# A change to a kernel

A Trainium2 kernel in Tile. Each change is traced through the code before it is run; then its result is given, and at the end why.

## The inputs

From the reference program:

~~~python
kernel_name = 'mk_sandwich_d1_jaxref_r8_cf1b76'
~~~

The reference program's inputs, by name, type and shape:

~~~text
L0_attn_x: float32 [16, 256, 256]
L0_attn_W_Q: float32 [16, 256, 128]
L0_attn_W_K: float32 [16, 256, 128]
L0_attn_W_V: float32 [16, 256, 128]
L0_attn_W_O: float32 [16, 128, 256]
L0_attn_b_Q: float32 [16, 128]
L0_attn_b_K: float32 [16, 128]
L0_attn_b_V: float32 [16, 128]
L0_attn_b_O: float32 [256]
L0_ffn_gate_W_packed: int32 [2048, 128]
L0_ffn_gate_scales: float32 [2048, 8]
L0_ffn_up_W_packed: int32 [2048, 128]
L0_ffn_up_scales: float32 [2048, 8]
L0_ffn_down_W_packed: int32 [256, 1024]
L0_ffn_down_scales: float32 [256, 64]
~~~

## The kernel

This version passes the check below.

~~~python
import math
from collections import deque
from contextlib import ExitStack
import concourse.bass as bass
import concourse.tile as tile
from concourse import mybir
from concourse._compat import with_exitstack
from concourse.masks import make_identity
F32 = mybir.dt.float32
F32R = mybir.dt.float32r
I32 = mybir.dt.int32
AF = mybir.ActivationFunctionType
ALU = mybir.AluOpType
B, S, D, H, E, FF = 16, 256, 256, 16, 128, 2048
P = 128
NT = B * S
TB = 512
NBLK = NT // TB
NG = 8
BIG = 1.0e30
EPS = 1e-5
@with_exitstack
def kernel_body(
    ctx: ExitStack,
    tc: tile.TileContext,
    x: bass.AP,
    wq: bass.AP,
    wk: bass.AP,
    wv: bass.AP,
    wo: bass.AP,
    bq: bass.AP,
    bk: bass.AP,
    bv: bass.AP,
    bo: bass.AP,
    gp: bass.AP,
    gs: bass.AP,
    up: bass.AP,
    us: bass.AP,
    dp: bass.AP,
    ds: bass.AP,
    out: bass.AP,
):
    nc = tc.nc
    qscale = -1.0 / math.sqrt(E)
    const = ctx.enter_context(tc.tile_pool(name="const", bufs=1))
    res = ctx.enter_context(tc.tile_pool(name="res", bufs=1))
    wp = ctx.enter_context(tc.tile_pool(name="w", bufs=2))
    work = ctx.enter_context(tc.tile_pool(name="work", bufs=2))
    small = ctx.enter_context(tc.tile_pool(name="small", bufs=4))
    dram = ctx.enter_context(tc.tile_pool(name="dram", bufs=1, space=bass.MemoryType.DRAM))
    ps = ctx.enter_context(tc.tile_pool(name="ps", bufs=1, space=bass.MemoryType.PSUM))
    def f(ap):
        return ap.bitcast(F32)
    ident = const.tile([P, P], F32, name="ident")
    make_identity(nc, ident)
    mask = const.tile([P, 2 * P], F32, name="mask")
    nc.gpsimd.memset(mask, 0.0)
    nc.gpsimd.affine_select(
        out=mask[:, P:], in_=mask[:, P:], pattern=[[-1, P]],
        compare_op=ALU.is_ge, fill=BIG, base=0, channel_multiplier=1,
    )
    mhalf = const.tile([P, 4], F32, name="mhalf")
    nc.gpsimd.memset(mhalf, -0.5)
    bqk = const.tile([P, 3, H], F32, name="bqk")
    nc.sync.dma_start(bqk[:, 0, :], bq)
    nc.sync.dma_start(bqk[:, 1, :], bk)
    nc.sync.dma_start(bqk[:, 2, :], bv)
    bqs = const.tile([P, H], F32, name="bqs")
    nc.vector.tensor_scalar_mul(bqs, bqk[:, 0, :], qscale)
    bob = const.tile([P, D], F32, name="bob")
    nc.sync.dma_start(bob, bo.unsqueeze(0).to_broadcast([P, D]))
    x1d = dram.tile([NT, D], F32, name="x1d")
    xT = {}
    xT2 = set()
    acc = {}
    urgent, idle = deque(), deque()
    turn = [0]
    def step(jobs):
        while jobs:
            try:
                next(jobs[0])
                return
            except StopIteration:
                jobs.popleft()
    def tick(every=2):
        turn[0] += 1
        step(urgent)
        if turn[0] % every == 0:
            step(idle)
    def finish(jobs):
        while jobs:
            step(jobs)
    def half(t, b, hf):
        r = b * TB + hf * S
        return t[r : r + S, :].rearrange("(t p) d -> p t d", p=P)
    def ln_stats(src):
        n = src.shape[1]
        st = small.tile([P, 2, 6], F32, tag="st", name="st")
        mv = small.tile([P, 2, 2], F32, tag="mv", name="mv")
        rs = small.tile([P, 2], F32, tag="rs", name="rs")
        for t in range(n):
            nc.vector.bn_stats(st[:, t, :], src[:, t, :])
        for t in range(n):
            nc.vector.bn_aggr(mv[:, t, :], st[:, t, :])
        nc.gpsimd.tensor_scalar(rs[:, :n], mv[:, :n, 1], EPS, 1.0, ALU.add, ALU.mult)
        nc.gpsimd.tensor_tensor(rs[:, :n], rs[:, :n], mhalf[:, :n], ALU.pow)
        return mv, rs
    def ln_apply(dst, src, mv, rs, strided=False):
        for t in range(src.shape[1]):
            i = src[:, t, :]
            o = dst[:, t, :]
            if strided:
                i = i.rearrange("p (h two) -> p two h", two=2)
                o = o.rearrange("p (two h) -> p two h", two=2)
            nc.vector.tensor_scalar(
                o, i, mv[:, t, 0:1], rs[:, t : t + 1], ALU.subtract, ALU.mult
            )
    def to_xT(b, hf, xn):
        tp = ps.tile([P, 2, S], F32, tag="tpa", name="tpx")
        for kt in range(2):
            for t in range(2):
                nc.tensor.transpose(
                    tp[:, kt, t * P : (t + 1) * P], xn[:, t, kt * P : (kt + 1) * P], ident
                )
        if hf == 0:
            xT[b] = res.tile([P, 2, 2, TB], F32R, tag=f"xT{b}", name=f"xT{b}")
        cols = slice(hf * S, (hf + 1) * S)
        hi, lo = xT[b][:, 0, :, cols], xT[b][:, 1, :, cols]
        nc.scalar.copy(hi, tp)
        nc.vector.tensor_tensor(lo, tp, f(hi), ALU.subtract)
    def ln1(b):
        for hf in range(2):
            xs = work.tile([P, 2, D], F32, tag="xs", name="xs", bufs=3)
            nc.sync.dma_start(xs, half(x, b, hf))
            mv, rs = ln_stats(xs)
            yield
            yield
            xn = work.tile([P, 2, D], F32, tag="xn", name="xn")
            ln_apply(xn, xs, mv, rs)
            yield
            to_xT(b, hf, xn)
            yield
    W = {}
    RAW = {}
    def w_load(g, n):
        src = {"q": wq, "k": wk, "v": wv, "o": wo}[n]
        raw = work.tile([P, 512], F32, tag="raw", name=f"raw{n}", bufs=4)
        nc.sync.dma_start(raw, src[g])
        RAW[g, n] = raw
    def w_split(g, n):
        raw = RAW.pop((g, n))
        w = wp.tile([P, 2, 512], F32R, tag=f"w{n}", name=f"w{n}", bufs=2)
        c = qscale if n == "q" else 1.0
        nc.scalar.activation(w[:, 0], raw, AF.Copy, scale=c)
        nc.vector.scalar_tensor_tensor(w[:, 1], raw, c, f(w[:, 0]), ALU.mult, ALU.subtract)
        W[n, g] = w.rearrange("p s (k c) -> p s k c", k=2)
    PASSES = ((0, 0), (0, 1), (1, 0))
    def mm3(o, terms, start=True, stop=True):
        n = 3 * len(terms)
        i = 0
        for lhs, rhs in terms:
            for a, c in PASSES:
                nc.tensor.matmul(o, lhs(a), rhs(c), start=start and i == 0, stop=stop and i == n - 1)
                i += 1
    Q, K, V, PR, PT, Z, SC = {}, {}, {}, {}, {}, {}, {}
    def st_qk(u):
        g, b, j = u
        h = 2 * g + j
        xt = xT[b]
        cols = slice(j * E, (j + 1) * E)
        pk = ps.tile([P, TB], F32, tag="pj", name="pk", bufs=3)
        mm3(pk, [(lambda a, kt=kt: W["k", g][:, a, kt, cols], lambda c, kt=kt: xt[:, c, kt, :]) for kt in range(2)])
        kh = work.tile([P, TB], F32R, tag="kh", name="kh")
        kl = work.tile([P, TB], F32R, tag="kl", name="kl")
        kr = work.tile([P, 2, P], F32, tag="kr", name="kr")
        bias = bqk[:, 1, h : h + 1]
        nc.scalar.activation(kh, pk, AF.Identity, bias=bias)
        nc.scalar.activation(kr, pk.rearrange("p (a c) -> p a c", a=2)[:, :, 0:P], AF.Identity, bias=bias)
        nc.vector.scalar_tensor_tensor(kl, pk, bias, f(kh), ALU.add, ALU.subtract)
        K[u] = (kh, kl, kr)
        pq = ps.tile([P, TB], F32, tag="pj", name="pq", bufs=3)
        mm3(pq, [(lambda a, kt=kt: W["q", g][:, a, kt, cols], lambda c, kt=kt: xt[:, c, kt, :]) for kt in range(2)])
        qh = work.tile([P, 2, P], F32R, tag="qh", name="qh")
        ql = work.tile([P, 2, P], F32R, tag="ql", name="ql")
        qr = work.tile([P, 2, P], F32, tag="qr", name="qr")
        bias = bqs[:, h : h + 1]
        pq2 = pq.rearrange("p (a c) -> p a c", a=2)
        nc.scalar.activation(qh, pq2[:, :, P:], AF.Identity, bias=bias)
        nc.scalar.activation(qr, pq2[:, :, 0:P], AF.Identity, bias=bias)
        nc.vector.scalar_tensor_tensor(ql, pq2[:, :, P:], bias, f(qh), ALU.add, ALU.subtract)
        Q[u] = (qh, ql, qr)
    def st_v(g, b, hf):
        xt = xT[b]
        pv = ps.tile([P, 2, 2 * E], F32, tag="pj", name="pv", bufs=3)
        for bi in range(2):
            tok = slice(bi * S + hf * P, bi * S + hf * P + P)
            mm3(pv[:, bi, :], [(lambda a, kt=kt: xt[:, a, kt, tok], lambda c, kt=kt: W["v", g][:, c, kt, :]) for kt in range(2)])
        if hf == 0:
            vh = work.tile([P, 2, 2 * E], F32R, tag="vh", name="vh")
            vl = work.tile([P, 2, 2 * E], F32R, tag="vl", name="vl")
            nc.scalar.copy(vh, pv)
            nc.vector.tensor_tensor(vl, pv, f(vh), ALU.subtract)
            V[g, b] = [vh, vl, None]
        else:
            vr = work.tile([P, 2, 2 * E], F32, tag="vr", name="vr")
            nc.vector.tensor_copy(vr, pv)
            V[g, b][2] = vr
    def st_s(u):
        qh, ql, qr = Q.pop(u)
        kh, kl, kr = K.pop(u)
        pr = work.tile([P, 2, 3, P], F32, tag="pr", name="pr")
        mn = small.tile([P, 2, 2], F32, tag="mn", name="mn")
        sm = small.tile([P, 2, 2], F32, tag="sm", name="sm")
        rc = small.tile([P, 2, 2], F32, tag="rc", name="rc")
        for bi in range(2):
            sc = ps.tile([P, 3 * P], F32, tag="sc", name="sc", bufs=2)
            ks = slice(bi * S, (bi + 1) * S)
            nc.tensor.matmul(sc[:, 0:P], qr[:, bi, :], kr[:, bi, :], start=True, stop=True)
            mm3(sc[:, P:], [(lambda a: (qh, ql)[a][:, bi, :], lambda c: (kh, kl)[c][:, ks])])
            for q, cs in ((0, slice(0, P)), (1, slice(P, 3 * P))):
                nc.vector.tensor_tensor_reduce(
                    sc[:, cs], sc[:, cs], mask[:, 2 * P - (cs.stop - cs.start) :], scale=1.0, scalar=3.0e38,
                    op0=ALU.add, op1=ALU.min, accum_out=mn[:, bi, q : q + 1],
                )
            prf = pr[:, bi].rearrange("p a c -> p (a c)")
            for q, cs in ((0, slice(0, P)), (1, slice(P, 3 * P))):
                nc.scalar.activation(
                    prf[:, cs], sc[:, cs], AF.Exp, bias=mn[:, bi, q : q + 1], scale=-1.0,
                    accum_out=sm[:, bi, q : q + 1],
                )
            nc.vector.reciprocal(rc[:, bi, :], sm[:, bi, :])
            for q, cs in ((0, slice(0, P)), (1, slice(P, 3 * P))):
                nc.gpsimd.tensor_scalar(
                    prf[:, cs], prf[:, cs], rc[:, bi, q : q + 1], 1.0, ALU.mult, ALU.mult
                )
        PR[u] = pr
    def st_t(u):
        pr = PR.pop(u)
        ta = ps.tile([P, 2, S], F32, tag="tpa", name="ta")
        tb = ps.tile([P, 2, P], F32, tag="tpb", name="tb")
        for bi in range(2):
            for c in range(2):
                nc.tensor.transpose(ta[:, bi, c * P : (c + 1) * P], pr[:, bi, c, :], ident)
        for bi in range(2):
            nc.tensor.transpose(tb[:, bi, :], pr[:, bi, 2, :], ident)
        ph = work.tile([P, 2, S], F32R, tag="ph", name="ph")
        pl = work.tile([P, 2, S], F32R, tag="pl", name="pl")
        pt = work.tile([P, 2, P], F32, tag="pt", name="pt")
        nc.scalar.copy(ph, ta)
        nc.vector.tensor_tensor(pl, ta, f(ph), ALU.subtract)
        nc.scalar.copy(pt, tb)
        PT[u] = (ph, pl, pt)
    def st_z(u):
        g, b, j = u
        ph, pl, pt = PT.pop(u)
        vh, vl, vr = V[g, b]
        e = slice(j * E, (j + 1) * E)
        pz = ps.tile([P, TB], F32, tag="pz", name="pz")
        for bi in range(2):
            o = pz[:, bi * S : (bi + 1) * S]
            mm3(o, [(lambda a: (vh, vl)[a][:, bi, e], lambda c: (ph, pl)[c][:, bi, :])], stop=False)
            nc.tensor.matmul(o[:, P:], vr[:, bi, e], pt[:, bi, :], start=False, stop=True)
        zh = work.tile([P, TB], F32R, tag="zh", name="zh", bufs=3)
        zl = work.tile([P, TB], F32R, tag="zl", name="zl", bufs=3)
        bias = bqk[:, 2, 2 * g + j : 2 * g + j + 1]
        nc.scalar.activation(zh, pz, AF.Identity, bias=bias)
        nc.vector.scalar_tensor_tensor(zl, pz, bias, f(zh), ALU.add, ALU.subtract)
        Z[u] = (zh, zl)
    def st_o(g, b, half):
        z = [Z[g, b, j] for j in range(2)]
        po = ps.tile([P, 2, D], F32, tag="pj", name="po", bufs=3)
        for t in range(2):
            tok = slice((2 * half + t) * P, (2 * half + t + 1) * P)
            mm3(po[:, t, :], [(lambda a, j=j: z[j][a][:, tok], lambda c, j=j: W["o", g][:, c, j, :]) for j in range(2)])
        if half == 0 and g == 0:
            acc[b] = res.tile([P, 4, D], F32, tag=f"acc{b}", name=f"acc{b}")
        a = acc[b][:, 2 * half : 2 * half + 2, :]
        nc.vector.tensor_tensor(a, po, bob.unsqueeze(1).to_broadcast([P, 2, D]) if g == 0 else a, ALU.add)
        if half == 1:
            for j in range(2):
                del Z[g, b, j]
            if g == NG - 1:
                urgent.append(mid(b))
    def mid(b):
        for hf in range(2):
            a = acc[b][:, 2 * hf : 2 * hf + 2, :]
            xs = work.tile([P, 2, D], F32, tag="xs", name="xs", bufs=3)
            nc.sync.dma_start(xs, half(x, b, hf))
            mv, rs = ln_stats(a)
            yield
            yield
            ln_apply(a, a, mv, rs)
            nc.gpsimd.tensor_tensor(xs, xs, a, ALU.add)
            nc.sync.dma_start(half(x1d, b, hf), xs)
            yield
            yield
            mv, rs = ln_stats(xs)
            yield
            yield
            xn = work.tile([P, 2, D], F32, tag="xn", name="xn")
            ln_apply(xn, xs, mv, rs, strided=True)
            yield
            to_xT(b, hf, xn)
            yield
        xT2.add(b)
    FW = {}
    FSRC = {"g": (gp, gs, "wq", 2), "u": (up, us, "wk", 2), "d": (dp, ds, "wo", 2)}
    def f_prep(g, n):
        psrc, ssrc, tag, bufs = FSRC[n]
        c = work.tile([P, 2, 256], I32, tag="raw", name="codes", bufs=4)
        pk = work.tile([P, 256], I32, tag="raw", name="packed", bufs=4)
        sc = work.tile([P, 256], F32, tag="vh", name="scales")
        nc.sync.dma_start(pk, psrc[g])
        nc.sync.dma_start(sc, ssrc[g].unsqueeze(1).to_broadcast([8, 16, 256]))
        nc.vector.tensor_scalar(c[:, 0, :], pk, 15, None, ALU.bitwise_and)
        nc.vector.tensor_scalar(c[:, 1, :], pk, 4, 15, ALU.arith_shift_right, ALU.bitwise_and)
        yield
        sg = work.tile([P, 2, 256], F32, tag="vl", name="sg")
        nc.vector.tensor_scalar(sg, c, 8.0, -2.0, ALU.is_ge, ALU.mult)
        nc.vector.tensor_scalar(c, c, 7, None, ALU.bitwise_and)
        yield
        v = work.tile([P, 2, 256], F32, tag="vr", name="v")
        t = work.tile([P, 2, 256], F32, tag="raw", name="t", bufs=4)
        nc.vector.tensor_scalar(t, c, 4.0, 0.5, ALU.max, ALU.mult)
        nc.vector.scalar_tensor_tensor(v, c, 0.5, t, ALU.mult, ALU.add)
        yield
        nc.vector.tensor_scalar(t, c, 6.0, 8.0, ALU.max, ALU.subtract)
        nc.gpsimd.tensor_tensor(v, v, t, ALU.add)
        yield
        nc.vector.scalar_tensor_tensor(v, sg, 1.0, v, ALU.add, ALU.mult)
        nc.gpsimd.tensor_tensor(v, v, sc.unsqueeze(1).to_broadcast([P, 2, 256]), ALU.mult)
        yield
        w = wp.tile([P, 2, 2, 256], F32R, tag=tag, name=f"w{n}", bufs=bufs)
        nc.scalar.copy(w[:, 0], v)
        yield
        nc.gpsimd.tensor_tensor(w[:, 1], v, f(w[:, 0]), ALU.subtract)
        FW[n, g] = w
        yield
    I = {}
    def st_gu(g, b, c):
        xt = xT[b]
        cols = slice(c * P, (c + 1) * P)
        pg = ps.tile([P, TB], F32, tag="pj", name="pg", bufs=3)
        mm3(pg, [(lambda a, kt=kt: FW["g", g][:, a, kt, cols], lambda s, kt=kt: xt[:, s, kt, :]) for kt in range(2)])
        pu = ps.tile([P, TB], F32, tag="sc", name="pu", bufs=2)
        mm3(pu, [(lambda a, kt=kt: FW["u", g][:, a, kt, cols], lambda s, kt=kt: xt[:, s, kt, :]) for kt in range(2)])
        ge = work.tile([P, TB], F32, tag="kh", name="ge")
        nc.scalar.activation(ge, pg, AF.Gelu_apprx_tanh)
        it = work.tile([P, TB], F32, tag="kl", name="it")
        nc.vector.tensor_tensor(it, pu, ge, ALU.mult)
        th, tl, bufs = (("zh", "zl", 3), ("ph", "pl", 2))[c]
        ih = work.tile([P, TB], F32R, tag=th, name="ih", bufs=bufs)
        il = work.tile([P, TB], F32R, tag=tl, name="il", bufs=bufs)
        nc.scalar.copy(ih, it)
        nc.vector.tensor_tensor(il, it, f(ih), ALU.subtract)
        I[g, b, c] = (ih, il)
    def st_d(g, b, half):
        i = [I[g, b, c] for c in range(2)]
        po = ps.tile([P, 2, D], F32, tag=("tpb", "pz")[half], name="pd")
        for t in range(2):
            tok = slice((2 * half + t) * P, (2 * half + t + 1) * P)
            mm3(po[:, t, :], [(lambda a, c=c: i[c][a][:, tok], lambda s, c=c: FW["d", g][:, s, c, :]) for c in range(2)])
        if half == 0 and g == 0:
            acc[b] = res.tile([P, 4, D], F32, tag=f"acc{b}", name=f"facc{b}")
        a = acc[b][:, 2 * half : 2 * half + 2, :]
        if g == 0:
            nc.vector.tensor_copy(a, po)
        else:
            nc.vector.tensor_tensor(a, po, a, ALU.add)
        if half == 1 and g == NG - 1:
            urgent.append(end(b))
    def end(b):
        for hf in range(2):
            a = acc[b][:, 2 * hf : 2 * hf + 2, :]
            xs = work.tile([P, 2, D], F32, tag="xs", name="x1", bufs=3)
            nc.sync.dma_start(xs, half(x1d, b, hf))
            mv, rs = ln_stats(a)
            yield
            yield
            ln_apply(a, a, mv, rs)
            nc.gpsimd.tensor_tensor(xs, xs, a, ALU.add)
            nc.sync.dma_start(half(out, b, hf), xs)
            yield
    units = [(g, b, j) for g in range(NG) for b in range(NBLK) for j in range(2)]
    N = len(units)
    pairs = [(g, b) for g in range(NG) for b in range(NBLK)]
    def split(g, n):
        w_split(g, n)
        yield
    for n in "kqvo":
        w_load(0, n)
    urgent.append(ln1(0))
    finish(urgent)
    for n in "kqvo":
        w_split(0, n)
    urgent.append(ln1(1))
    for i in range(-2, N + 1):
        p = i // 2
        if i % 2 == 0 and 0 <= p < len(pairs):
            g, b = pairs[p]
            if g == 0 and b + 2 < NBLK:
                urgent.append(ln1(b + 2))
            if g + 1 < NG:
                if b == 0:
                    for n in "kqvo":
                        w_load(g + 1, n)
                if 2 <= b < 6:
                    idle.append(split(g + 1, "kqvo"[b - 2]))
            elif b < 3:
                idle.append(f_prep(0, "gud"[b]))
        if i + 1 >= 0 and i + 1 < N:
            st_s(units[i + 1])
            tick()
        odd = i % 2 == 1
        fills = [None, None]
        if not odd and p - 1 >= 0:
            fills = [lambda hf=hf: st_o(*pairs[p - 1], hf) for hf in range(2)]
        if odd and p + 1 < len(pairs):
            fills = [lambda hf=hf: st_v(*pairs[p + 1], hf) for hf in range(2)]
        if fills[0]:
            fills[0]()
            tick()
        if 0 <= i < N:
            st_z(units[i])
            tick()
        if i + 2 < N:
            st_qk(units[i + 2])
            tick()
            tick()
        if fills[1]:
            fills[1]()
            tick()
        if i + 1 >= 0 and i + 1 < N:
            st_t(units[i + 1])
            tick()
    finish(idle)
    for i in range(len(pairs) + 1):
        if i < len(pairs):
            g, b = pairs[i]
            if b == 0:
                finish(idle)
            if g + 1 < NG and b < 3:
                idle.append(f_prep(g + 1, "gud"[b]))
            while b not in xT2:
                step(urgent)
            st_gu(g, b, 0)
            tick(1)
        if i > 0:
            st_d(*pairs[i - 1], 0)
            tick(1)
        if i < len(pairs):
            st_gu(g, b, 1)
            tick(1)
        if i > 0:
            st_d(*pairs[i - 1], 1)
            tick(1)
    finish(urgent)
_OUTS = [((NT, D), "float32")]
def kernel(**inputs):
    import numpy as np
    import concourse.bacc as bacc
    from concourse.bass_utils import run_bass_kernel_spmd
    a = {n.removeprefix("L0_"): np.asarray(v) for n, v in inputs.items()}
    def heads(w):
        return w.reshape(NG, 2, 2, P, E).transpose(0, 3, 2, 1, 4).reshape(NG, P, 512)
    def rows(w):
        return w.reshape(NG, P, 2, P).transpose(0, 3, 2, 1).reshape(NG, P, 256)
    def row_scales(s):
        return s.reshape(NG, P, 2, 8).transpose(0, 3, 2, 1).reshape(NG, 8, 256)
    laid = {
        "x": a["attn_x"].reshape(NT, D),
        "wq": heads(a["attn_W_Q"]),
        "wk": heads(a["attn_W_K"]),
        "wv": heads(a["attn_W_V"]),
        "wo": a["attn_W_O"].reshape(NG, 2, E, D).transpose(0, 2, 1, 3).reshape(NG, P, 512),
        "bq": a["attn_b_Q"].T,
        "bk": a["attn_b_K"].T,
        "bv": a["attn_b_V"].T,
        "bo": a["attn_b_O"],
        "gp": rows(a["ffn_gate_W_packed"]),
        "gs": row_scales(a["ffn_gate_scales"]),
        "up": rows(a["ffn_up_W_packed"]),
        "us": row_scales(a["ffn_up_scales"]),
        "dp": a["ffn_down_W_packed"].reshape(D, NG, P).transpose(1, 2, 0),
        "ds": a["ffn_down_scales"].reshape(D, NG, 8).transpose(1, 2, 0),
    }
    nc = bacc.Bacc("TRN2", target_bir_lowering=False, num_devices=1)
    arrays, args = {}, []
    for name, v in laid.items():
        v = np.ascontiguousarray(v)
        arrays[f"in_{name}"] = v
        args.append(nc.dram_tensor(f"in_{name}", v.shape, mybir.dt.from_np(v.dtype), kind="ExternalInput").ap())
    for i, (shape, dtype) in enumerate(_OUTS):
        dt = mybir.dt.from_np(np.dtype(dtype))
        args.append(nc.dram_tensor(f"out_{i}", shape, dt, kind="ExternalOutput").ap())
    with tile.TileContext(nc) as tc:
        kernel_body(tc, *args)
    r = run_bass_kernel_spmd(nc, [arrays], core_ids=[0])
    return r.results[0]["out_0"].reshape(B, S, D)
~~~

## The check

Each version is built for the chip and then run in the instruction-level simulator with its race detector on. The run must end, and the outputs must be finite and agree with the reference within bounds. A version can fail by a data race, a semaphore race, a deadlock, NaN or inf, wrong values, a read of memory that it has not written, or a refusal by the build. The simulator fills memory that was never written with NaN and refuses most reads of bytes that still belong to an earlier tile. Tile gives a tile its slot at its first write; tiles of one tag take their slots in the order in which the code first writes them, while other ready work may be reordered; a deadlock over slots is found when the kernel is built.

## Change 1, to the kernel above

~~~diff
--- before.py
+++ after.py
@@ -46,7 +46,7 @@
     res = ctx.enter_context(tc.tile_pool(name="res", bufs=1))
     wp = ctx.enter_context(tc.tile_pool(name="w", bufs=2))
     work = ctx.enter_context(tc.tile_pool(name="work", bufs=2))
-    small = ctx.enter_context(tc.tile_pool(name="small", bufs=4))
+    small = ctx.enter_context(tc.tile_pool(name="small", bufs=3))
     dram = ctx.enter_context(tc.tile_pool(name="dram", bufs=1, space=bass.MemoryType.DRAM))
     ps = ctx.enter_context(tc.tile_pool(name="ps", bufs=1, space=bass.MemoryType.PSUM))
     def f(ap):
@@ -62,13 +62,8 @@
     mhalf = const.tile([P, 4], F32, name="mhalf")
     nc.gpsimd.memset(mhalf, -0.5)
     bqk = const.tile([P, 3, H], F32, name="bqk")
-    nc.sync.dma_start(bqk[:, 0, :], bq)
-    nc.sync.dma_start(bqk[:, 1, :], bk)
-    nc.sync.dma_start(bqk[:, 2, :], bv)
     bqs = const.tile([P, H], F32, name="bqs")
-    nc.vector.tensor_scalar_mul(bqs, bqk[:, 0, :], qscale)
     bob = const.tile([P, D], F32, name="bob")
-    nc.sync.dma_start(bob, bo.unsqueeze(0).to_broadcast([P, D]))
     x1d = dram.tile([NT, D], F32, name="x1d")
     xT = {}
     xT2 = set()
@@ -93,30 +88,30 @@
     def half(t, b, hf):
         r = b * TB + hf * S
         return t[r : r + S, :].rearrange("(t p) d -> p t d", p=P)
-    def ln_stats(src):
-        n = src.shape[1]
-        st = small.tile([P, 2, 6], F32, tag="st", name="st")
-        mv = small.tile([P, 2, 2], F32, tag="mv", name="mv")
-        rs = small.tile([P, 2], F32, tag="rs", name="rs")
+    def ln_stats(srcs):
+        n = len(srcs)
+        st = small.tile([P, 4, 6], F32, tag="st", name="st")
+        mv = small.tile([P, 4, 2], F32, tag="mv", name="mv")
+        rs = small.tile([P, 4], F32, tag="rs", name="rs")
         for t in range(n):
-            nc.vector.bn_stats(st[:, t, :], src[:, t, :])
+            nc.vector.bn_stats(st[:, t, :], srcs[t])
         for t in range(n):
             nc.vector.bn_aggr(mv[:, t, :], st[:, t, :])
         nc.gpsimd.tensor_scalar(rs[:, :n], mv[:, :n, 1], EPS, 1.0, ALU.add, ALU.mult)
         nc.gpsimd.tensor_tensor(rs[:, :n], rs[:, :n], mhalf[:, :n], ALU.pow)
         return mv, rs
-    def ln_apply(dst, src, mv, rs, strided=False):
-        for t in range(src.shape[1]):
-            i = src[:, t, :]
-            o = dst[:, t, :]
-            if strided:
-                i = i.rearrange("p (h two) -> p two h", two=2)
-                o = o.rearrange("p (two h) -> p two h", two=2)
-            nc.vector.tensor_scalar(
-                o, i, mv[:, t, 0:1], rs[:, t : t + 1], ALU.subtract, ALU.mult
-            )
+    def pairs_of_h(ap, out):
+        return ap.rearrange("p (two h) -> p two h" if out else "p (h two) -> p two h", two=2)
+    def ln_apply(dst, src, mv, rs, t):
+        nc.vector.tensor_scalar(dst, src, mv[:, t, 0:1], rs[:, t : t + 1], ALU.subtract, ALU.mult)
+    def ln_shift(mv, rs, n):
+        nb = small.tile([P, 4], F32, tag="nb", name="nb")
+        nc.vector.scalar_tensor_tensor(nb[:, :n], mv[:, :n, 0], -1.0, rs[:, :n], ALU.mult, ALU.mult)
+        return nb
+    def ln_apply_act(dst, src, nb, rs, t):
+        nc.scalar.activation(dst, src, AF.Identity, bias=nb[:, t : t + 1], scale=rs[:, t : t + 1])
     def to_xT(b, hf, xn):
-        tp = ps.tile([P, 2, S], F32, tag="tpa", name="tpx")
+        tp = ps.tile([P, 2, S], F32, tag="tpb", name="tpx")
         for kt in range(2):
             for t in range(2):
                 nc.tensor.transpose(
@@ -128,15 +123,24 @@
         hi, lo = xT[b][:, 0, :, cols], xT[b][:, 1, :, cols]
         nc.scalar.copy(hi, tp)
         nc.vector.tensor_tensor(lo, tp, f(hi), ALU.subtract)
+    def x_load(src, b, hf):
+        xs = work.tile([P, 2, D], F32, tag="xs", name="xs", bufs=4)
+        nc.sync.dma_start(xs, half(src, b, hf))
+        return xs
     def ln1(b):
+        xs = [x_load(x, b, hf) for hf in range(2)]
+        yield
+        yield
+        yield
+        mv, rs = ln_stats([xs[hf][:, t, :] for hf in range(2) for t in range(2)])
+        yield
+        yield
+        yield
         for hf in range(2):
-            xs = work.tile([P, 2, D], F32, tag="xs", name="xs", bufs=3)
-            nc.sync.dma_start(xs, half(x, b, hf))
-            mv, rs = ln_stats(xs)
-            yield
-            yield
             xn = work.tile([P, 2, D], F32, tag="xn", name="xn")
-            ln_apply(xn, xs, mv, rs)
+            for t in range(2):
+                ln_apply(xn[:, t, :], xs[hf][:, t, :], mv, rs, 2 * hf + t)
+            yield
             yield
             to_xT(b, hf, xn)
             yield
@@ -203,7 +207,7 @@
             V[g, b] = [vh, vl, None]
         else:
             vr = work.tile([P, 2, 2 * E], F32, tag="vr", name="vr")
-            nc.vector.tensor_copy(vr, pv)
+            nc.scalar.copy(vr, pv)
             V[g, b][2] = vr
     def st_s(u):
         qh, ql, qr = Q.pop(u)
@@ -282,57 +286,73 @@
             if g == NG - 1:
                 urgent.append(mid(b))
     def mid(b):
+        a = [acc[b][:, t, :] for t in range(4)]
+        xs = [x_load(x, b, hf) for hf in range(2)]
+        xt = [xs[t // 2][:, t % 2, :] for t in range(4)]
+        mv, rs = ln_stats(a)
+        yield
+        yield
+        yield
+        nb = ln_shift(mv, rs, 4)
         for hf in range(2):
-            a = acc[b][:, 2 * hf : 2 * hf + 2, :]
-            xs = work.tile([P, 2, D], F32, tag="xs", name="xs", bufs=3)
-            nc.sync.dma_start(xs, half(x, b, hf))
-            mv, rs = ln_stats(a)
-            yield
-            yield
-            ln_apply(a, a, mv, rs)
-            nc.gpsimd.tensor_tensor(xs, xs, a, ALU.add)
-            nc.sync.dma_start(half(x1d, b, hf), xs)
-            yield
-            yield
-            mv, rs = ln_stats(xs)
-            yield
-            yield
+            for t in range(2 * hf, 2 * hf + 2):
+                ln_apply_act(a[t], a[t], nb, rs, t)
+            yield
+            nc.gpsimd.tensor_tensor(xs[hf], xs[hf], acc[b][:, 2 * hf : 2 * hf + 2, :], ALU.add)
+            nc.sync.dma_start(half(x1d, b, hf), xs[hf])
+            yield
+        yield
+        mv, rs = ln_stats(xt)
+        yield
+        yield
+        yield
+        nb = ln_shift(mv, rs, 4)
+        for hf in range(2):
             xn = work.tile([P, 2, D], F32, tag="xn", name="xn")
-            ln_apply(xn, xs, mv, rs, strided=True)
+            for t in range(2):
+                ln_apply_act(
+                    pairs_of_h(xn[:, t, :], True), pairs_of_h(xt[2 * hf + t], False), nb, rs, 2 * hf + t
+                )
+            yield
             yield
             to_xT(b, hf, xn)
             yield
         xT2.add(b)
     FW = {}
-    FSRC = {"g": (gp, gs, "wq", 2), "u": (up, us, "wk", 2), "d": (dp, ds, "wo", 2)}
-    def f_prep(g, n):
-        psrc, ssrc, tag, bufs = FSRC[n]
-        c = work.tile([P, 2, 256], I32, tag="raw", name="codes", bufs=4)
-        pk = work.tile([P, 256], I32, tag="raw", name="packed", bufs=4)
-        sc = work.tile([P, 256], F32, tag="vh", name="scales")
+    FV = {}
+    FSRC = {"g": (gp, gs, "wq"), "u": (up, us, "wk"), "d": (dp, ds, "wo")}
+    def f_decode(g, n):
+        psrc, ssrc, _ = FSRC[n]
+        ld = work.tile([P, 2, 256], F32, tag="xn", name="ld")
+        pk, sc = ld[:, 0, :].bitcast(I32), ld[:, 1, :]
         nc.sync.dma_start(pk, psrc[g])
         nc.sync.dma_start(sc, ssrc[g].unsqueeze(1).to_broadcast([8, 16, 256]))
+        yield
+        yield
+        c = work.tile([P, 2, 256], I32, tag="xs", name="codes", bufs=4)
+        sg = work.tile([P, 2, 256], F32, tag="xs", name="sg", bufs=4)
+        t = work.tile([P, 2, 256], F32, tag="xs", name="t", bufs=4)
+        v = work.tile([P, 2, 256], F32, tag="raw", name="v", bufs=4)
         nc.vector.tensor_scalar(c[:, 0, :], pk, 15, None, ALU.bitwise_and)
         nc.vector.tensor_scalar(c[:, 1, :], pk, 4, 15, ALU.arith_shift_right, ALU.bitwise_and)
-        yield
-        sg = work.tile([P, 2, 256], F32, tag="vl", name="sg")
         nc.vector.tensor_scalar(sg, c, 8.0, -2.0, ALU.is_ge, ALU.mult)
+        yield
         nc.vector.tensor_scalar(c, c, 7, None, ALU.bitwise_and)
-        yield
-        v = work.tile([P, 2, 256], F32, tag="vr", name="v")
-        t = work.tile([P, 2, 256], F32, tag="raw", name="t", bufs=4)
         nc.vector.tensor_scalar(t, c, 4.0, 0.5, ALU.max, ALU.mult)
+        yield
         nc.vector.scalar_tensor_tensor(v, c, 0.5, t, ALU.mult, ALU.add)
-        yield
         nc.vector.tensor_scalar(t, c, 6.0, 8.0, ALU.max, ALU.subtract)
         nc.gpsimd.tensor_tensor(v, v, t, ALU.add)
         yield
+        yield
         nc.vector.scalar_tensor_tensor(v, sg, 1.0, v, ALU.add, ALU.mult)
         nc.gpsimd.tensor_tensor(v, v, sc.unsqueeze(1).to_broadcast([P, 2, 256]), ALU.mult)
-        yield
-        w = wp.tile([P, 2, 2, 256], F32R, tag=tag, name=f"w{n}", bufs=bufs)
+        FV[n, g] = v
+        yield
+    def f_split(g, n):
+        v = FV.pop((n, g))
+        w = wp.tile([P, 2, 2, 256], F32R, tag=FSRC[n][2], name=f"w{n}", bufs=2)
         nc.scalar.copy(w[:, 0], v)
-        yield
         nc.gpsimd.tensor_tensor(w[:, 1], v, f(w[:, 0]), ALU.subtract)
         FW[n, g] = w
         yield
@@ -354,42 +374,59 @@
         nc.scalar.copy(ih, it)
         nc.vector.tensor_tensor(il, it, f(ih), ALU.subtract)
         I[g, b, c] = (ih, il)
+    PD = deque(["tpb", "pz", "tpa"])
     def st_d(g, b, half):
         i = [I[g, b, c] for c in range(2)]
-        po = ps.tile([P, 2, D], F32, tag=("tpb", "pz")[half], name="pd")
-        for t in range(2):
-            tok = slice((2 * half + t) * P, (2 * half + t + 1) * P)
-            mm3(po[:, t, :], [(lambda a, c=c: i[c][a][:, tok], lambda s, c=c: FW["d", g][:, s, c, :]) for c in range(2)])
+        last = g == NG - 1
+        PD.rotate(-1)
+        po = ps.tile([P, 2, D], F32, tag=PD[0], name="pd")
         if half == 0 and g == 0:
             acc[b] = res.tile([P, 4, D], F32, tag=f"acc{b}", name=f"facc{b}")
-        a = acc[b][:, 2 * half : 2 * half + 2, :]
-        if g == 0:
-            nc.vector.tensor_copy(a, po)
-        else:
-            nc.vector.tensor_tensor(a, po, a, ALU.add)
-        if half == 1 and g == NG - 1:
-            urgent.append(end(b))
-    def end(b):
-        for hf in range(2):
-            a = acc[b][:, 2 * hf : 2 * hf + 2, :]
-            xs = work.tile([P, 2, D], F32, tag="xs", name="x1", bufs=3)
-            nc.sync.dma_start(xs, half(x1d, b, hf))
-            mv, rs = ln_stats(a)
-            yield
-            yield
-            ln_apply(a, a, mv, rs)
-            nc.gpsimd.tensor_tensor(xs, xs, a, ALU.add)
-            nc.sync.dma_start(half(out, b, hf), xs)
-            yield
+        each = 1 if last and b == NBLK - 1 else 2
+        for t in range(2):
+            n = 2 * half + t
+            tok = slice(n * P, (n + 1) * P)
+            mm3(po[:, t, :], [(lambda a, c=c: i[c][a][:, tok], lambda s, c=c: FW["d", g][:, s, c, :]) for c in range(2)])
+            if (t + 1) % each == 0:
+                a = acc[b][:, n + 1 - each : n + 1, :]
+                p = po[:, t + 1 - each : t + 1, :]
+                if g == 0:
+                    nc.vector.tensor_copy(a, p)
+                else:
+                    nc.vector.tensor_tensor(a, p, a, ALU.add)
+                if last:
+                    urgent.append(end(b, n + 1 - each, each))
+    def end(b, first, n):
+        r = b * TB + first * P
+        rows = [y[r : r + n * P, :].rearrange("(t p) d -> p t d", p=P) for y in (x1d, out)]
+        a = acc[b][:, first : first + n, :]
+        xs = work.tile([P, 2, D], F32, tag="xs", name="x1", bufs=4)[:, :n, :]
+        nc.sync.dma_start(xs, rows[0])
+        mv, rs = ln_stats([a[:, t, :] for t in range(n)])
+        yield
+        yield
+        nb = ln_shift(mv, rs, n)
+        for t in range(n):
+            ln_apply_act(a[:, t, :], a[:, t, :], nb, rs, t)
+        (nc.vector if b == NBLK - 1 else nc.gpsimd).tensor_tensor(xs, xs, a, ALU.add)
+        nc.sync.dma_start(rows[1], xs)
+        yield
     units = [(g, b, j) for g in range(NG) for b in range(NBLK) for j in range(2)]
     N = len(units)
     pairs = [(g, b) for g in range(NG) for b in range(NBLK)]
     def split(g, n):
         w_split(g, n)
         yield
+    first = ln1(0)
+    next(first)
     for n in "kqvo":
         w_load(0, n)
-    urgent.append(ln1(0))
+    nc.sync.dma_start(bqk[:, 0, :], bq)
+    nc.sync.dma_start(bqk[:, 1, :], bk)
+    nc.sync.dma_start(bqk[:, 2, :], bv)
+    nc.vector.tensor_scalar_mul(bqs, bqk[:, 0, :], qscale)
+    nc.sync.dma_start(bob, bo.unsqueeze(0).to_broadcast([P, D]))
+    urgent.append(first)
     finish(urgent)
     for n in "kqvo":
         w_split(0, n)
@@ -404,10 +441,12 @@
                 if b == 0:
                     for n in "kqvo":
                         w_load(g + 1, n)
-                if 2 <= b < 6:
-                    idle.append(split(g + 1, "kqvo"[b - 2]))
+                if 1 <= b < 3:
+                    idle.extend(split(g + 1, n) for n in ("kq", "vo")[b - 1])
+                if g == NG - 2 and 3 <= b < 6:
+                    idle.append(f_decode(0, "gud"[b - 3]))
             elif b < 3:
-                idle.append(f_prep(0, "gud"[b]))
+                idle.append(f_split(0, "gud"[b]))
         if i + 1 >= 0 and i + 1 < N:
             st_s(units[i + 1])
             tick()
@@ -435,24 +474,24 @@
             tick()
     finish(idle)
     for i in range(len(pairs) + 1):
-        if i < len(pairs):
+        now = i < len(pairs)
+        stages = []
+        if now:
             g, b = pairs[i]
             if b == 0:
                 finish(idle)
             if g + 1 < NG and b < 3:
-                idle.append(f_prep(g + 1, "gud"[b]))
+                idle.append(f_decode(g + 1, "gud"[b]))
+                idle.append(f_split(g + 1, "gud"[b]))
             while b not in xT2:
                 step(urgent)
-            st_gu(g, b, 0)
-            tick(1)
+            stages.extend((st_gu, (g, b, c)) for c in range(2))
         if i > 0:
-            st_d(*pairs[i - 1], 0)
-            tick(1)
-        if i < len(pairs):
-            st_gu(g, b, 1)
-            tick(1)
-        if i > 0:
-            st_d(*pairs[i - 1], 1)
+            stages.extend((st_d, (*pairs[i - 1], hf)) for hf in range(2))
+        if 0 < i < len(pairs) - 1:
+            stages = [stages[n] for n in (0, 2, 1, 3)]
+        for st, args in stages:
+            st(*args)
             tick(1)
     finish(urgent)
 _OUTS = [((NT, D), "float32")]
~~~

### Trace

**1. Hunks in order.**
- `small` bufs 4→3 (tags st, mv, rs, mn, sm, rc, new nb).
- Loads of `bqk`, `bqs`, `bob` leave the top of the body.
- `ln_stats` takes a list, tiles widen to 4; new `ln_shift`, `ln_apply_act` (ScalarE).
- `to_xT` PSUM tag tpa→tpb.
- `x_load`, tag xs bufs 4; `ln1` holds both halves.
- `vr` copy moves to ScalarE.
- `mid` rewritten over four tiles.
- `f_prep` becomes `f_decode` (tags xn, xs×3, raw) and `f_split`.
- `st_d` rotates over tpb, pz, tpa; `end(b, first, n)`.
- Prologue reordered; splits at b=1,2; `f_decode(0)` at g=6, b=3..5; `f_split(0)` at g=7, b<3.
- FFN stage order built as a list.

**2. PSUM.** Before: tpa 1, tpb 1, pj 3, sc 2, pz 1 = 8 banks. tpb already held `pd` of `[P,2,D]` fp32 = 2048 bytes; `tp` is `[P,2,S]` = 2048 bytes. `pd` under tpa is also 2048 bytes. The count stays at 8, and each of these tiles has its readers traced in the same function as its writers, so one slot per tag suffices.

**3. SBUF.** xs grows by one slot, +2048 bytes per partition. `ld`, `c`, `sg`, `t`, `v` are each 2×256×4 = 2048 bytes, the size of the xn, xs and raw slots. `small`: st 96×3 against 48×4 (padded 64×4), +32; mv 32×3; rs and nb 32×3 padded; mn, sm, rc lose a slot each. The total is close enough to need a sum. res: xT 8×8192 + acc 8×4096 = 98304. wp: 4×2×4096 = 32768. work: xs 8192, xn 4096, raw 8192, kh, kl 8192, kr 2048, qh, ql, qr 6144, vh, vl, vr 12288, pr 6144, ph, pl 8192, pt 2048, zh, zl 12288 = 77824. const: 512+1024+32+192+64+1024 = 2848. small: 288+96×6 = 864. Sum 212608. The Trainium skill, "SBUF — State Buffer", gives about 208 KiB usable, about 212,800 bytes. That leaves about 200 bytes; it fits, narrowly.

**4. Moved constant loads.** `bqk`, `bqs`, `bob` are written right after `w_load(0, n)`, before `finish(urgent)`. The first reader outside the prologue, `st_qk(units[0])` at i=-2, is traced later. `ln1(0)` up to its first `yield` only loads x. All are written before use.

**5. ln1 pacing.** Is `xT[b]` defined before it is used? `ln1` now has 6 + 2×3 = 12 yields, and the second `to_xT` runs on the 12th `next`. Ticks per iteration in steady state: st_s 1, fill 1, st_z 1, st_qk 2, fill 1, st_t 1 = 7, so 14 per pair. `xT[1]` is first read by `st_qk(units[2])` at i=0.
- i=-2: even, p=-1, no append; `i+1 = -1` skips st_s and st_t; fills need p-1≥0, none; st_qk(units[0]) gives 2 ticks. Total 2.
- i=-1: odd, p=-1; st_s 1, st_v(pairs[0],0) 1, no st_z, st_qk(units[1]) 2, st_v 1, st_t 1 = 6. Total 8.
- i=0: p=0, `ln1(2)` appended; st_s 1 (9); no fills as p-1<0; st_z 1 (10); then `st_qk(units[2])`, unit (0,1,0), runs `xt = xT[b]` with b=1.

**6. State of ln1(1) after 10 steps.** Step 1 loads; steps 2, 3 idle; step 4 `ln_stats`; 5, 6 idle; step 7 `ln_apply` for hf=0; step 8 idle; step 9 `to_xT(1, 0)`, which creates `xT[1]` and writes `cols` 0:256; step 10 `ln_apply` for hf=1; step 11 idle; step 12 `to_xT(1, 1)`, writing `cols` 256:512. After 10 ticks the key exists, so no Python error arises, but only `xT[1][:, :, :, 0:256]` has a writer in trace order. In the old code the generator had 4 steps per half and the second `to_xT` fell on step 8, within the 10 ticks.

**7. The read.** `mm3(pk, ... xt[:, c, kt, :])` reads all 512 columns of `xT[1]`, and the `pq` group follows inside the same `st_qk` call. The two `tick()` calls after it are steps 11 and 12, so `to_xT(1, 1)` is traced after these matmuls. Dependencies follow trace order: the later write of columns 256:512 waits for the read rather than preceding it. In the trace the transposes of `to_xT(1, 1)` also stand behind. Tag `xT1` is in `res` with bufs=1 and this is its first tile, so those bytes were never written. The moving operand of `pk` covers uninitialised SBUF for tokens 256..511 of block 1.

**8. Recount against `tick`.** `tick` does `step(urgent)` once per call. `finish(urgent)` drains `first` before `urgent.append(ln1(1))`, so `ln1(1)` starts from step 1 at the first tick. `w_split(0, n)` has no ticks. At i=-1, `i // 2 = -1` and `i % 2 == 1`, so `p + 1 = 0` selects st_v(pairs[0]), as counted. At i=-2 the test `0 <= i < N` fails, as does it at i=-1. The count of 10 stands; 12 are needed. No `while b not in ...` guard exists in the attention loop.

**9. What the bytes do.** The unwritten columns feed `pk[:, 256:512]` and `pq[:, 256:512]`, then `kh`, `kl`, `kr`, `qh`, `ql`, `qr` for bi=1, then `sc`, `Exp`, `pz`, `acc[1]`. If the read were let through as NaN fill, NaN would appear in `pk` and reach the output rows 768..1023. The read of unwritten memory comes first.

**10. Later ln1 calls.** `ln1(2)` starts at tick 13; `st_qk(units[4])` at i=2 comes after i=0 (ticks to 13: st_t), i=1 (7, to 20), then st_s, st_o, st_z (23). That is 11 steps of `ln1(2)`, one short again. `ln1(3)` starts at 25 and is needed after tick 37: 13 steps, enough.

**11. Build-time slot deadlock?** It would precede the run. raw: at g=6, b=0 four loads of group 7 fill 4 slots; the splits at b=1,2 free them; three `v` tiles take 3 slots until `f_split` at g=7. No `w_load` follows. `f_split(0,"g")` takes wq's slot of group 6, whose last reader `st_qk` was traced earlier; wo of group 6 is last read by `st_o(6,7)` at b=0 of group 7, before b=2. xs in attention: `ln1` ended at g=0, `f_decode` takes 3 of 4. In the FFN loop, `mid(6)`/`mid(7)` hold 2 xs slots while `f_decode(1,"g")` wants 3: five against four. At i=0 `mid(7)` may still be live; `t` would then take the slot of an older tile whose last VectorE reads are traced later. Counting: `mid` has about 19 steps and arrives each 14 ticks, so a backlog remains; `f_decode` allocates `c`, `sg`, `t` on its third step, within i=0. `t` is first written on the fourth step by VectorE, needing a slot held by a `mid` tile whose remaining readers are on ScalarE and may depend on `ln_shift` on VectorE. The scheduler may reorder ready work, and slot order per tag allows `t` to wait until `mid` releases `xs`, unless a later `x_load` precedes; `mid` needs no further xs slot to finish. No cycle is shown.

**12. Operands.** `ln_apply_act` uses `[P,1]` fp32 bias and scale pointers in SBUF; x·rs − mean·rs matches the old formula. `end` with n=1 slices `[:, :1]` consistently; `nc.scalar.copy(vr, pv)` reads PSUM legally.

**13. Weighing.** Certain on every schedule: `st_qk((0,1,0))` reads `xT[1]` columns 256:512 two steps before their writer is traced. Possible but not shown: an xs slot cycle or the narrow margin refusing the build. The forecast is a read of never-written SBUF by the `pk` matmuls, with NaN as the alternative report.

Verdict before the run: it reads memory that it has not written, or goes out of bounds (chance of passing: 3 in 100).

### Result

The version deadlocked.

~~~text
DeadlockException: Deadlock detected!
Tile xn_15406 (needed by I-15407, InstActivation from kernel.py::112) is waiting for a slot of tag 'xn' (without tag= or offset=, a tile's tag is its name) of pool 'work' (bufs=2); all of that tag's slots are held by ld_15190, ld_15387.
Tile t_15245 (needed by I-15268, InstTensorScalarPtr from kernel.py::341) is waiting for a slot of tag 'xs' of pool 'work' (bufs=4); all of that tag's slots are held by codes_15243, sg_15244, xs_15137, xs_15139.
If the tiles on a line above must be live at the same time, raise bufs= for their tag or give some of them another tag.
  line 535, in kernel: with tile.TileContext(nc) as tc:
~~~

## Trying a fix

The `xs` line: `t_15245` needs a slot, but `codes_15243`, `sg_15244`, `xs_15137` and `xs_15139` hold all four. The last two come from `mid`, whose backlog continues into the FFN loop. Two rows of `mid` plus `codes`, `sg`, `t` make five against `bufs=4`. The `xn` line closes the ring: `xn_15406` of `mid`, needed to release its rows, waits for two `ld` tiles, whose last uses lie behind `t`. The change set this off by giving `f_decode` tags `xn` and `xs`. In FFN passes it needs tags that `mid` never takes; `vh`, `vl`, `vr`, `pr` are idle there and large enough, so decoding keeps its pace. Steps 6 and 10 found another slip: `ln1(1)` needs 12 steps and gets 10, `ln1(2)` gets 11. Two early steps supply both.

~~~diff
--- before.py
+++ after.py
@@ -324,5 +324,6 @@
     def f_decode(g, n):
         psrc, ssrc, _ = FSRC[n]
-        ld = work.tile([P, 2, 256], F32, tag="xn", name="ld")
+        tl, tc_, tsg, tt, nb = ("vh", "vl", "vr", "pr", 2) if g else ("xn", "xs", "xs", "xs", 4)
+        ld = work.tile([P, 2, 256], F32, tag=tl, name="ld")
         pk, sc = ld[:, 0, :].bitcast(I32), ld[:, 1, :]
         nc.sync.dma_start(pk, psrc[g])
@@ -330,7 +331,7 @@
         yield
         yield
-        c = work.tile([P, 2, 256], I32, tag="xs", name="codes", bufs=4)
-        sg = work.tile([P, 2, 256], F32, tag="xs", name="sg", bufs=4)
-        t = work.tile([P, 2, 256], F32, tag="xs", name="t", bufs=4)
+        c = work.tile([P, 2, 256], I32, tag=tc_, name="codes", bufs=nb)
+        sg = work.tile([P, 2, 256], F32, tag=tsg, name="sg", bufs=nb)
+        t = work.tile([P, 2, 256], F32, tag=tt, name="t", bufs=nb)
         v = work.tile([P, 2, 256], F32, tag="raw", name="v", bufs=4)
         nc.vector.tensor_scalar(c[:, 0, :], pk, 15, None, ALU.bitwise_and)
@@ -432,4 +433,6 @@
         w_split(0, n)
     urgent.append(ln1(1))
+    for _ in range(2):
+        step(urgent)
     for i in range(-2, N + 1):
         p = i // 2
~~~

In the FFN passes `mid` and `f_decode` no longer share a tag, so neither can wait for the other's slot; `f_decode(0)` in attention runs before any `mid` exists. The new tags hold 2048 bytes or more, so the space total is unchanged. With two early steps, `ln1(1)` has 12 and `ln1(2)` 13 before their readers. The remaining risk is the narrow margin and a further fault that the deadlock hid; neither looks likely. Chance of passing: 88 in 100.

The patched version passed the check.

The run confirms that the patched version builds, is clean and gives right values in the simulator; it was not run on a chip. For the check it cures the deadlock, with no order added and the change kept. The two early `ln1(1)` steps were not tested alone, and they hold by tick count only: the attention loop has no `while` guard on `xT`, a place to mend as well.

## Why change 1 failed

The check states the rule: tiles of one tag are first written in code order. A holder whose last use stands later in the code is no fault in itself, since other ready work may be reordered. A deadlock needs a ring: the holder's last use must itself wait, for instance through its data or through the slots or the first-write order of a tag, for the first write of the tile that wants the slot. Before the change `f_prep` used `raw`, `vh`, `vl` and `vr`, none of them a tag of `mid`, so a backlog of `mid` could not meet it.

On a chip. The build stops while the instructions are being ordered, so no program exists and nothing reaches a chip.

The trace in hindsight. Step 11 went wrong. It counted "five against four" on `xs`, then closed with "`mid` needs no further xs slot to finish. No cycle is shown." It did not check the other tag of `mid`: its `xn` tile competes with `ld`, which step 1 had listed under xn. Ticking `urgent` and `idle` together shows the two `ld` writes at FFN ticks 1 and 9, ahead of the `xn` write at tick 10.

Step 11 also miscounted. `mid` has 17 yields, not "about 19". From the append of `mid(0)` to the FFN loop there are 87 ticks, 5×17 + 2, so the live job is `mid(5)`, after two of its steps, not `mid(6)` or `mid(7)`. `c` and `sg` are first written at FFN tick 3, in i=1, not "within i=0". When `t` is first written, at tick 4, the GpSimd add and the store for hf=1 and the VectorE `bn_stats` of `ln_stats(xt)` are still to be traced, so the "remaining readers" are not only on ScalarE. Step 13 carried the error into the verdict with "Possible but not shown".

The early read of `xT[1]` in steps 5 to 8 recounts correctly, 10 ticks where 12 are needed, but the build-time deadlock comes first, and no run shows that read. The patched version does not have it: two calls of `step(urgent)` supply the missing steps.

To carry over. When a change moves a generator's tiles onto tags that an interleaved generator also uses, tick both by hand and count live tiles against `bufs`. For any overfull tag, list every other tag its holders still need before they release.
